# Software-pipelining the attention loop's side work: reciprocal-std, second layer norm, normalisation and slot evacuation spread over steps

A Trainium2 kernel in raw Bass, reviewed for correctness before it was run.

## The reference

~~~python
import numpy as np
import jax
import jax.numpy as jnp
def _softmax(x, axis=-1):
    return jax.nn.softmax(x, axis=axis)
def _gelu(x):
    return jax.nn.gelu(x, approximate=True)
def _silu(x):
    return jax.nn.silu(x)
def _sigmoid(x):
    return jax.nn.sigmoid(x)
def _layernorm(x, axis=-1, eps=1e-05):
    m = jnp.mean(x, axis=axis, keepdims=True)
    v = jnp.var(x, axis=axis, keepdims=True)
    return (x - m) / jnp.sqrt(v + eps)
def _scatter_add(tgt, idx, src, axis=0):
    return tgt.at[idx].add(src)
def _segment_sum(src, seg, n):
    return jax.ops.segment_sum(src, seg, n)
kernel_name = 'mk_flamingo_gated_d1_seqx_r2_4460f4'
def setup_inputs(seed: int=0):
    np.random.seed(seed)
    _w = jnp.asarray
    def _rec_inputs():
        import jax
        import jax.numpy as jnp
        _rk = jax.random.key(seed)
        x = -0.0002928 + 1 * jax.random.normal(jax.random.fold_in(_rk, 1), (4, 1024, 512), jnp.float32)
        _lenS = 1024 - jax.random.randint(jax.random.fold_in(_rk, 7), (4,), 0, max(1, 1024 // 4) + 1, jnp.int32)
        _lenS2 = 1024 - jax.random.randint(jax.random.fold_in(_rk, 8), (4,), 0, max(1, 1024 // 4) + 1, jnp.int32)
        _ctx_1024P = jax.random.normal(jax.random.fold_in(_rk, 11), (4, 16, 512), jnp.float32)
        _ctx_1024c = jax.random.dirichlet(jax.random.fold_in(_rk, 511), 0.3 * jnp.ones((16,), jnp.float32), (4, 1024))
        _ctx_1024t = jnp.einsum('bsk,bkd->bsd', _ctx_1024c, _ctx_1024P)
        _ctx_1024t = _ctx_1024t * jax.lax.rsqrt(jnp.mean(jnp.square(_ctx_1024t)) + 1e-12) * 0.953939
        ctx_1024 = -1.39393e-06 + 0.999914 * (_ctx_1024t + 0.3 * jax.random.normal(jax.random.fold_in(_rk, 611), (4, 1024, 512), jnp.float32))
        _g = jax.random.normal(jax.random.fold_in(_rk, 9001), (2, 1), jnp.float32)
        _g = jnp.sign(_g) * jnp.maximum(jnp.abs(_g), 1.0) + (_g == 0) * 1.0
        g_xattn = _g[0]
        g_ffn = _g[1]
        return (x, ctx_1024, g_xattn, g_ffn)
    x, ctx_1024, g_xattn, g_ffn = _rec_inputs()
    def _L0_xattn_setup():
        import jax, jax.numpy as jnp
        import numpy as np
        ROPE_BASE = 10000.0
        def rotate_half(x):
            d = x.shape[-1] // 2
            return jnp.concatenate([-x[..., d:], x[..., :d]], axis=-1)
        def rope_cos_sin(seq_len, head_dim, dtype=jnp.float32):
            inv_freq = 1.0 / ROPE_BASE ** (jnp.arange(0, head_dim, 2, dtype=jnp.float32) / head_dim)
            t = jnp.arange(seq_len, dtype=jnp.float32)
            freqs = jnp.outer(t, inv_freq)
            emb = jnp.concatenate([freqs, freqs], axis=-1)
            return (jnp.cos(emb).astype(dtype), jnp.sin(emb).astype(dtype))
        def alibi_slopes(num_heads):
            return jnp.asarray([2.0 ** (-8.0 * i / num_heads) for i in range(1, num_heads + 1)], dtype=jnp.float32)
        key = jax.random.key(seed)
        k1, k2, k3 = jax.random.split(key, 3)
        B, T, H = (2, 1024, 512)
        return {'q': jax.random.normal(k1, (B, T, H), dtype=jnp.float32), 'k': jax.random.normal(k2, (B, T, H), dtype=jnp.float32), 'v': jax.random.normal(k3, (B, T, H), dtype=jnp.float32), 'num_heads': 16}
    _L0_xattn_all = _L0_xattn_setup()
    _L0_xattn_in = {k: v for k, v in _L0_xattn_all.items() if k in ()}
    del _L0_xattn_all
    def _L0_ffn_setup():
        import jax, jax.numpy as jnp
        import numpy as np
        BLOCK = 32
        W_BITS = 4
        ACT_BITS = 16
        def act_qdq(x):
            qmax = 2.0 ** (ACT_BITS - 1) - 1.0
            scale = jnp.maximum(jnp.max(jnp.abs(x)) / qmax, 1e-12)
            return jnp.clip(jnp.round(x / scale), -qmax - 1.0, qmax) * scale
        def fixed_qdq_u16(x):
            scale = 1.0 / 65536.0
            return jnp.clip(jnp.round(x / scale), 0.0, 65535.0) * scale
        def lpbq_dequant(w):
            O, I = w.shape
            qmax = 2.0 ** (W_BITS - 1) - 1.0
            wb = w.reshape(O, I // BLOCK, BLOCK)
            s = jnp.maximum(jnp.max(jnp.abs(wb), axis=-1, keepdims=True) / qmax, 1e-12)
            wq = jnp.clip(jnp.round(wb / s), -qmax - 1.0, qmax) * s
            return wq.reshape(O, I)
        key = jax.random.key(seed)
        k1, k2, k3, k4 = jax.random.split(key, 4)
        B, S, H, I = (2, 2048, 512, 1536)
        x = jax.random.normal(k1, (B, S, H), jnp.float32)
        w_gate = jax.random.normal(k2, (I, H), jnp.float32) * 0.02
        w_up = jax.random.normal(k3, (I, H), jnp.float32) * 0.02
        w_down = jax.random.normal(k4, (H, I), jnp.float32) * 0.02
        return {'x': x, 'w_gate': w_gate, 'w_up': w_up, 'w_down': w_down}
    _L0_ffn_all = _L0_ffn_setup()
    _L0_ffn_in = {k: v for k, v in _L0_ffn_all.items() if k in ('w_gate', 'w_up', 'w_down')}
    del _L0_ffn_all
    return {'x': x, 'ctx_1024': ctx_1024, 'g_xattn': g_xattn, 'g_ffn': g_ffn, 'L0_ffn_w_gate': _L0_ffn_in['w_gate'], 'L0_ffn_w_up': _L0_ffn_in['w_up'], 'L0_ffn_w_down': _L0_ffn_in['w_down']}
def reference(x, ctx_1024, g_xattn, g_ffn, L0_ffn_w_gate, L0_ffn_w_up, L0_ffn_w_down):
    import jax
    import jax.numpy as jnp
    def _L0_xattn_ref(q, k, v, num_heads):
        import jax, jax.numpy as jnp
        import numpy as np
        ROPE_BASE = 10000.0
        def rotate_half(x):
            d = x.shape[-1] // 2
            return jnp.concatenate([-x[..., d:], x[..., :d]], axis=-1)
        def rope_cos_sin(seq_len, head_dim, dtype=jnp.float32):
            inv_freq = 1.0 / ROPE_BASE ** (jnp.arange(0, head_dim, 2, dtype=jnp.float32) / head_dim)
            t = jnp.arange(seq_len, dtype=jnp.float32)
            freqs = jnp.outer(t, inv_freq)
            emb = jnp.concatenate([freqs, freqs], axis=-1)
            return (jnp.cos(emb).astype(dtype), jnp.sin(emb).astype(dtype))
        def alibi_slopes(num_heads):
            return jnp.asarray([2.0 ** (-8.0 * i / num_heads) for i in range(1, num_heads + 1)], dtype=jnp.float32)
        B, T, H = q.shape
        nh = num_heads
        hd = H // nh
        q = q.reshape(B, T, nh, hd)
        k = k.reshape(B, T, nh, hd)
        v = v.reshape(B, T, nh, hd)
        cos, sin = rope_cos_sin(T, hd, q.dtype)
        cos = cos[None, :, None, :]
        sin = sin[None, :, None, :]
        q = q * cos + rotate_half(q) * sin
        k = k * cos + rotate_half(k) * sin
        rel = jnp.arange(T)[None, :] - jnp.arange(T)[:, None]
        bias = alibi_slopes(nh)[:, None, None] * rel.astype(q.dtype)
        scale = 1.0 / jnp.sqrt(jnp.asarray(hd, dtype=q.dtype))
        scores = jnp.einsum('bqhd,bkhd->bhqk', q, k) * scale + bias[None]
        attn = jax.nn.softmax(scores, axis=-1)
        out = jnp.einsum('bhqk,bkhd->bqhd', attn, v)
        return out.reshape(B, T, H)
    def _L0_ffn_ref(x, w_gate, w_up, w_down):
        import jax, jax.numpy as jnp
        import numpy as np
        BLOCK = 32
        W_BITS = 4
        ACT_BITS = 16
        def act_qdq(x):
            qmax = 2.0 ** (ACT_BITS - 1) - 1.0
            scale = jnp.maximum(jnp.max(jnp.abs(x)) / qmax, 1e-12)
            return jnp.clip(jnp.round(x / scale), -qmax - 1.0, qmax) * scale
        def fixed_qdq_u16(x):
            scale = 1.0 / 65536.0
            return jnp.clip(jnp.round(x / scale), 0.0, 65535.0) * scale
        def lpbq_dequant(w):
            O, I = w.shape
            qmax = 2.0 ** (W_BITS - 1) - 1.0
            wb = w.reshape(O, I // BLOCK, BLOCK)
            s = jnp.maximum(jnp.max(jnp.abs(wb), axis=-1, keepdims=True) / qmax, 1e-12)
            wq = jnp.clip(jnp.round(wb / s), -qmax - 1.0, qmax) * s
            return wq.reshape(O, I)
        x = act_qdq(x)
        up = act_qdq(x @ lpbq_dequant(w_up).T)
        gate = act_qdq(x @ lpbq_dequant(w_gate).T)
        sig = fixed_qdq_u16(jax.nn.sigmoid(gate))
        gate = act_qdq(gate * sig)
        o = act_qdq(gate * up)
        return o @ lpbq_dequant(w_down).T
    x = x + jnp.tanh(g_xattn[0]) * _L0_xattn_ref(_layernorm(x, axis=-1), ctx_1024, ctx_1024, 16)
    x = x + jnp.tanh(g_ffn[0]) * _L0_ffn_ref(_layernorm(x, axis=-1), L0_ffn_w_gate, L0_ffn_w_up, L0_ffn_w_down)
    return x
_drawn_inputs = setup_inputs
def setup_inputs(seed=0):
    import zlib
    import numpy as np
    out = dict(_drawn_inputs(seed))
    spreads = {}
    factors = {}
    for name, (base, spread) in spreads.items():
        noise = np.random.default_rng([zlib.crc32(name.encode()), seed]).standard_normal(out[name].shape)
        drawn = base * np.exp(spread * noise) if base else spread * noise
        out[name] = jnp.asarray(drawn.astype(out[name].dtype))
    for name, factor in factors.items():
        out[name] = (out[name] * factor).astype(out[name].dtype)
    return out
~~~

## The kernel before

This version passed the check below.

Parts that the change does not touch are left out, as marked.

~~~python
from contextlib import ExitStack
import concourse.bass as bass
import numpy as np
from concourse import mybir
ALU = mybir.AluOpType
ACT = mybir.ActivationFunctionType
AX = mybir.AxisListType
F32 = mybir.dt.float32
F32R = mybir.dt.float32r
F16 = mybir.dt.float16
I16 = mybir.dt.int16
U16 = mybir.dt.uint16
RMAX = bass.bass_isa.ReduceOp.max
B, T, H, NH, HD, I = 4, 1024, 512, 16, 32, 1536
N = B * T
NT = N // 128
OT = I // 128
CC = H // 128
NCH = N // 512
MAGIC = 12582912.0
QMAX = 32767.0
SCALE = float(np.float32(1.0) / np.sqrt(np.float32(HD)))
NQ = B * NH // 4
NHALF = 2 * NQ
LEAD = 3
class Program:
# ... lines 27 to 31 left out
    def sem(self, name):
        if name not in self.sems:
            self.sems[name] = self.ctx.enter_context(self.nc.semaphore(name))
            self.count[name] = 0
        return self.sems[name]
    def wait(self, eng, waits):
        for t in waits:
            if t is None:
                continue
            name, value = t
# ... lines 42 to 44 left out
            s = self.sems[name]
            self.q[eng].append(lambda e, s=s, value=value: e.wait_ge(s, value))
    def op(self, eng, fn, waits, sig=True):
        self.wait(eng, waits)
        if not sig:
            self.q[eng].append(fn)
            return None
        name = "s_" + eng
        s = self.sem(name)
        self.count[name] += 1
        self.q[eng].append(lambda e: fn(e).then_inc(s, 1))
        return (name, self.count[name])
    def dma(self, key, out, in_, *waits, eng="sp"):
        self.wait(eng, waits)
        s = self.sem("d_" + key)
        self.count["d_" + key] += 16
        self.q[eng].append(lambda e: e.dma_start(out, in_).then_inc(s, 16))
        return ("d_" + key, self.count["d_" + key])
    def barrier(self):
# ... lines 64 to 66 left out
    def mm(self, o, l, r, start, stop, *w, sig=False, skip=False):
        return self.op("pe", lambda e: e.matmul(o, l, r, start=start, stop=stop, skip_group_check=skip), w, sig)
    def tr(self, o, i, ident, *w, sig=False):
        return self.op("pe", lambda e: e.transpose(o, i, ident), w, sig)
    def act(self, o, i, f, *w, scale=1.0, bias=0.0):
        return self.op("act", lambda e: e.activation(o, i, f, bias=bias, scale=scale), w)
    def tt(self, eng, o, a, b, op, *w, sig=True):
        return self.op(eng, lambda e: e.tensor_tensor(o, a, b, op), w, sig)
    def ts(self, eng, o, a, s1, s2, op0, op1, *w, sig=True):
        if op1 is None:
            return self.op(eng, lambda e: e.tensor_scalar(o, a, s1, None, op0), w, sig)
        return self.op(eng, lambda e: e.tensor_scalar(o, a, s1, s2, op0, op1), w, sig)
    def stt(self, o, a, s, b, op0, op1, *w):
        return self.op("dve", lambda e: e.scalar_tensor_tensor(o, a, s, b, op0, op1), w)
    def maxabs(self, o, i, *w):
        return self.op("dve", lambda e: e.tensor_reduce(o, i, AX.X, ALU.max, apply_absolute_value=True), w)
    def rowmax(self, o, i, *w):
        return self.op("dve", lambda e: e.tensor_reduce(o, i, AX.X, ALU.max), w)
    def rowmin(self, o, i, *w):
        return self.op("dve", lambda e: e.tensor_reduce(o, i, AX.X, ALU.min), w)
    def product_max(self, o, a, b, acc, *w):
        return self.op("dve", lambda e: e.tensor_tensor_reduce(out=o, in0=a, in1=b, scale=1.0, scalar=0.0, op0=ALU.mult,
# ... lines 89 to 104 left out
def flamingo_block_kernel(nc, x, ctx_in, gx, gf, wg, wu, wd, cos_d, sin_d, id_d, bias_d, out):
    with ExitStack() as ctx:
        P = Program(nc, ctx)
        A = Arena(nc)
# ... lines 109 to 130 left out
def build(nc, ctx, P, A, x, ctx_in, gx, gf, wg, wu, wd, cos_d, sin_d, id_d, bias_d, out):
    x2_d = nc.dram_tensor("x2_scratch", (N, H), F32).ap()
    gate_d = nc.dram_tensor("gate_scratch", (OT, 128, N), F32).ap()
    up_d = nc.dram_tensor("up_scratch", (OT, 128, N), F32).ap()
    wt_d = [[nc.dram_tensor(f"wt{m}{j}_scratch", (128, OT, H), F16).ap() for j in range(2)] for m in range(3)]
# ... lines 136 to 140 left out
    quad = [ctx.enter_context(nc.psum_tensor(f"quad{i}", [128, 1024], F32)) for i in range(4)]
# ... lines 142 to 147 left out
    half = A("half", [128, 8], F32)
    mv1 = A("mv1", [128, NT, 2], F32)
    mv2 = A("mv2", [128, NT, 2], F32)
    rs1 = A("rs1", [128, NT], F32)
    rs2 = A("rs2", [128, NT], F32)
    nwt = [A(f"nwt{i}", [128, 8], F32) for i in range(4)]
    ymax = A("ymax", [128, NT], F32)
    red = [A(f"red{i}", [128, 1], F32) for i in range(12)]
    qs = A("qs", [128, 24], F32)
    wmx = A("wmx", [128, 12], F32)
    mxt = A("mxt", [128, 48], F32)
    mxg = A("mxg", [128, 48], F32)
    start_of_phase = A.at
    t_id = P.dma("id", ident[:, :], id_d)
    P.dma("g", gg[:, 0:1], gx.rearrange("(a n) -> a n", a=1).to_broadcast([128, 1]))
    t_g = P.dma("g", gg[:, 1:2], gf.rearrange("(a n) -> a n", a=1).to_broadcast([128, 1]))
    t_tg = P.act(tg[:, :], gg[:, :], ACT.Tanh, t_g)
    t_half = P.fill("pool", half[:, :], -0.5)
    NXL, NWL, NWQ, NP = 4, 3, 2, 4
    cos = A("cos", [128, 8, HD], F32)
    sin = A("sin", [128, 8, HD], F32)
    biasr = A("biasr", [32, T], F32R)
    ones = A("ones", [128, HD], F32)
    xg = [A(f"xg{i}", [128, 8, 128], F32) for i in range(3)]
    cg = [A(f"cg{i}", [128, 8, 128], F32) for i in range(3)]
    xn = A("xn", [128, 8, 128], F32)
    t1 = [A(f"t1{i}", [128, 8, 128], F32) for i in range(2)]
    t2 = A("t2", [128, 8, 128], F32)
    hi = [A(f"hi{i}", [128, T], F32R) for i in range(2)]
    lo = [A(f"lo{i}", [128, T], F32R) for i in range(2)]
    QA = [A(f"QA{i}", [128, 2 * T], F32R) for i in range(4)]
    KA = [A(f"KA{i}", [128, 2 * T], F32R) for i in range(4)]
    Pb = [A(f"P{i}", [128, 4, 512], F32) for i in range(NP)]
    Ps = [A(f"Ps{i}", [128, 4, 512], F32) for i in range(2)]
    numT = A("numT", [128, 512], F32)
    denT = A("denT", [128, 512], F32)
    rdn = [A(f"rdn{i}", [128, 4, 4], F32) for i in range(2)]
    x2s = [A(f"x2s{i}", [128, 8, 128], F32) for i in range(2)]
    cm = [A(f"cm{i}", [128, 2, 16], F32) for i in range(2)]
    crow = [A(f"crow{i}", [16, 128], F32R) for i in range(2)]
    st1 = [A(f"st1{i}", [128, 6], F32) for i in range(2)]
    st2 = A("st2", [128, 8, 4, 6], F32)
    rmx = A("rmx", [128, 8, 4], F32)
    rmn = A("rmn", [128, 8, 4], F32)
    ya = [A(f"ya{i}", [128, 8], F32) for i in range(4)]
    wsc = A("wsc", [128, 12 * 16], F32)
    wrc = A("wrc", [128, 12 * 16], F32)
    x_and_w = A.at
    xl = [A(f"xl{i}", [128, H], F32) for i in range(NXL)]
    A.at = x_and_w
    wl = [A(f"wl{i}", [128, 512], F32) for i in range(NWL)]
    wq = [A(f"wq{i}", [128, 512], F32) for i in range(NWQ)]
    wh = [[A(f"wh{i}{j}", [128, 512], F16) for j in range(2)] for i in range(2)]
    end_of_attention = A.at
    P.dma("cs", cos[:, :, :], cos_d)
    t_cs = P.dma("cs", sin[:, :, :], sin_d)
    t_ones = P.fill("pool", ones[:, :], 1.0)
    slot_free = [None] * 4
    slot_at = [0]
    def slot():
        k = slot_at[0] % 4
        slot_at[0] += 1
        return k, slotb[k]
    rstd_done = [None]
    def rstd(mv, rs, a, last):
        s = slice(8 * a, 8 * a + 8)
        t = P.ts("dve", nwt[0][:, :], mv[:, s, 1], 1e-5, None, ALU.add, None, last, rstd_done[0])
        t0 = P.tt("pool", nwt[1][:, :], nwt[0][:, :], half[:, :], ALU.pow, t, t_half)
        t = P.tt("dve", nwt[2][:, :], nwt[1][:, :], nwt[1][:, :], ALU.mult, t0)
        t = P.tt("dve", nwt[3][:, :], nwt[2][:, :], nwt[0][:, :], ALU.mult, t)
        t = P.ts("dve", nwt[2][:, :], nwt[3][:, :], -0.5, 1.5, ALU.mult, ALU.add, t)
        t = P.tt("dve", rs[:, s], nwt[1][:, :], nwt[2][:, :], ALU.mult, t)
        rstd_done[0] = t
        return t
    xl_free = [None] * NXL
    st_free = [None, None]
    t_rs1 = [None] * B
    t_xl = {}
    def ln1_steps(first, last):
        a, z = 8 * first, 8 * last
        for n in range(a, z + 2):
            if n < z:
                k = n % NXL
                t_xl[n] = P.dma(f"xl{k}", xl[k][:, :], x_rows[128 * n:128 * n + 128, :], xl_free[k])
            if n >= a + 2:
                m = n - 2
                t = P.op("dve", lambda e, m=m: e.bn_stats(st1[m % 2][:, :], xl[m % NXL][:, :]), [t_xl[m], st_free[m % 2]])
                xl_free[m % NXL] = t
                st_free[m % 2] = P.op("dve", lambda e, m=m: e.bn_aggr(mv1[:, m, :], st1[m % 2][:, :]), [t])
                if m % 8 == 7:
                    t_rs1[m // 8] = rstd(mv1, rs1, m // 8, st_free[m % 2])
            yield
    wl_free = [None] * NWL
    wq_free = [None] * NWQ
    wh_free = [[None] * 2, [None] * 2]
    sc_free = [None]
    t_w = [[None] * 4 for _ in range(3)]
    n_w = [0]
    def w_tile(m, k):
        if m < 2:
            return (wg, wu)[m][128 * k:128 * k + 128, :]
        return wd[128 * (k // 3):128 * (k // 3) + 128, 512 * (k % 3):512 * (k % 3) + 512]
    def weight_steps(m):
        loaded, scaled = {}, {}
        def load(k):
            j = n_w[0] % NWL
            n_w[0] += 1
            loaded[k] = (j, P.dma(f"wl{j}", wl[j][:, :], w_tile(m, k), wl_free[j], eng="act"))
        def rounded(k):
            j, t = loaded[k]
            c = k % NWQ
            blk = wl[j][:, :].rearrange("p (b e) -> p b e", e=32)
            rb = wrc[:, 16 * k:16 * k + 16].unsqueeze(2).to_broadcast([128, 16, 32])
            sb = wsc[:, 16 * k:16 * k + 16].unsqueeze(2).to_broadcast([128, 16, 32])
            t = P.tt("dve", blk, blk, rb, ALU.mult, t, t_rc)
            t = P.ts("dve", wl[j][:, :], wl[j][:, :], MAGIC, MAGIC, ALU.add, ALU.subtract, t)
            t = P.tt("pool", wq[c][:, :].rearrange("p (b e) -> p b e", e=32), blk, sb, ALU.mult, t, t_sc, wq_free[c])
            wl_free[j] = t
            scaled[k] = t
            sc_free[0] = t
        def rest(n, h, s, ps, th):
            tl = P.tt("dve", wh[h][1][:, :], ps[:, 0:512], wh[h][0][:, :], ALU.subtract, th, wh_free[h][1])
            slot_free[s] = tl
            for i, tw in ((0, th), (1, tl)):
                if m < 2:
                    dst, src = wt_d[m][i][:, n, :], wh[h][i][:, :]
                else:
                    ct, pc = n // 3, n % 3
                    dst = wt_d[m][i][:, 4 * pc:4 * pc + 4, 128 * ct:128 * ct + 128]
                    src = wh[h][i][:, :].rearrange("p (a n) -> p a n", a=4)
                wh_free[h][i] = P.dma(f"wh{h}{i}", dst, src, tw)
            t_w[m] = wh_free[0] + wh_free[1]
        for k in range(14):
            if k < 12:
                load(k)
            if k >= 2:
                j, t = loaded[k - 2]
                t = P.maxabs(wsc[:, 16 * (k - 2):16 * (k - 2) + 16], wl[j][:, :].rearrange("p (b e) -> p b e", e=32), t, sc_free[0])
                wl_free[j] = t
            yield
        t = P.ts("dve", wsc[:, :], wsc[:, :], 1.0 / 7.0, 1e-12, ALU.mult, ALU.max, t)
        t_rc = P.recip(wrc[:, :], wsc[:, :], t, sc_free[0])
        t_mx = P.rowmax(wmx[:, 4 * m:4 * m + 1], wsc[:, :], t)
        yield
        t_mx = P.op("pool", lambda e: e.partition_all_reduce(wmx[:, 4 * m + 1:4 * m + 2], wmx[:, 4 * m:4 * m + 1], 128, RMAX), [t_mx])
        load(0)
        yield
        load(1)
        yield
        t = P.ts("dve", wmx[:, 4 * m + 2:4 * m + 3], wmx[:, 4 * m + 1:4 * m + 2], 1.0 / 256.0, None, ALU.mult, None, t_mx)
        t = P.recip(wmx[:, 4 * m + 3:4 * m + 4], wmx[:, 4 * m + 2:4 * m + 3], t)
        t_sc = P.ts("dve", wsc[:, :], wsc[:, :], wmx[:, 4 * m + 3:4 * m + 4], None, ALU.mult, None, t)
        for k in range(14):
            if k + 2 < 12:
                load(k + 2)
            late = []
            if k >= 2:
                n = k - 2
                c, h = n % NWQ, n % 2
                s, ps = slot()
                for a in range(4):
                    tp = P.tr(ps[:, 128 * a:128 * a + 128], wq[c][:, 128 * a:128 * a + 128], ident[:, :],
                              scaled[n], slot_free[s], t_id, sig=a == 3)
                wq_free[c] = tp
                th = P.act(wh[h][0][:, :], ps[:, 0:512], ACT.Copy, tp, wh_free[h][0])
                late.append(lambda: rest(n, h, s, ps, th))
            if k < 12:
                late.append(lambda: rounded(k))
            yield lambda: [f() for f in late]
    t_load = [None] * NQ
    xg_free = [None] * 3
    cg_free = [None] * 3
    t_rope = [[None, None] for _ in range(NQ)]
    xn_free = [None]
    t1_free = [None, None]
    t2_free = [None]
    hi_free = [None, None]
    def load_quad(p):
        b, g, k = p // 4, p % 4, p % 3
        c = slice(128 * g, 128 * g + 128)
        tb = P.dma(f"cg{k}", cg[k][:, :, :], cr[b, :, :, c], cg_free[k])
        ta = P.dma(f"xg{k}", xg[k][:, :, :], xr[b, :, :, c], xg_free[k])
        t_load[p] = (ta, tb)
    def normalize(p):
        b, k = p // 4, p % 3
        for i in range(8):
            n = 8 * b + i
            t = P.ts("dve", xn[:, i, :], xg[k][:, i, :], mv1[:, n, 0:1], rs1[:, n:n + 1], ALU.subtract, ALU.mult,
                     t_load[p][0], t_rs1[b], xn_free[0])
        return t
    def rope(p, w, ts_):
        src = cg[p % 3] if w else xn
        v = src[:, :, :].rearrange("p i (h d) -> p i h d", d=HD)
        o1 = t1[w][:, :, :].rearrange("p i (h d) -> p i h d", d=HD)
        o2 = t2[:, :, :].rearrange("p i (h d) -> p i h d", d=HD)
        cb = cos[:, :, :].unsqueeze(2).to_broadcast([128, 8, 4, HD])
        sb = sin[:, :, :].unsqueeze(2).to_broadcast([128, 8, 4, HD])
        ta = P.tt("pool", o1, v, cb, ALU.mult, ts_, t_cs, t1_free[w])
        yield
        P.tt("pool", o2[:, :, :, 0:16], v[:, :, :, 16:32], sb[:, :, :, 0:16], ALU.mult, t2_free[0])
        tb = P.tt("pool", o2[:, :, :, 16:32], v[:, :, :, 0:16], sb[:, :, :, 16:32], ALU.mult)
        yield
        t = P.tt("pool", t1[w][:, :, :], t1[w][:, :, :], t2[:, :, :], ALU.add, ta, tb)
        t2_free[0] = t
        if w == 0:
            xn_free[0] = tb
        t_rope[p][w] = t
        yield
    t_hl = [[None, None] for _ in range(NQ)]
    def transposed(p, w, half):
        s, ps = slot()
        for i in range(4):
            tp = P.tr(ps[:, 128 * i:128 * i + 128], t1[w][:, 4 * half + i, :], ident[:, :], t_rope[p][w], slot_free[s], t_id, sig=i == 3)
        if half:
            t1_free[w] = tp
        c = slice(512 * half, 512 * half + 512)
        th = P.act(hi[w][:, c], ps, ACT.Copy, tp, hi_free[w])
        def later():
            slot_free[s] = tl = P.tt("dve", lo[w][:, c], ps, hi[w][:, c], ALU.subtract, th, hi_free[w])
            t_hl[p][w] = (th, tl)
        return later
    buf_free = [None] * 4
    t_stack = [[None, None] for _ in range(NQ)]
    def stack(p):
        (qh, ql), (kh, kl) = t_hl[p]
        for j in range(2):
            k = 2 * (p % 2) + j
            h0 = 4 * (p % 4) + 2 * j
            for a in range(2):
                r = slice(32 * (2 * j + a), 32 * (2 * j + a) + 32)
                c = slice(a * T, a * T + T)
                for w, dst, rows in ((0, QA[k], ((hi, qh), (hi, qh), (lo, ql))), (1, KA[k], ((hi, kh), (lo, kl), (hi, kh)))):
                    for n, (src, ts_) in enumerate(rows):
                        P.dma(f"st{k}", dst[32 * n:32 * n + 32, c].bitcast(F32), src[w][r, :].bitcast(F32), ts_, buf_free[k])
            for i in range(2):
                t = P.dma(f"st{k}", KA[k][96 + i:97 + i, :].bitcast(F32).rearrange("a (h t) -> a h t", h=2),
                          biasr[16 * i + h0:16 * i + h0 + 2, :].bitcast(F32), t_bias, *t_aux[k])
            t_stack[p][j] = t
        for w in range(2):
            hi_free[w] = t_stack[p][1]
    cm_free = [None, None]
    crow_free = [None, None]
    t_max = [None] * NHALF
    t_c = [None] * NHALF
    def max_step(H, n):
        p, qc, c, h, qt = H // 2, H % 2, n % 2, n // 2 % 4, n // 8
        j, a = h // 2, h % 2
        k = 2 * (p % 2) + j
        q0 = a * T + 512 * qc + 128 * qt
        sl, ps = slot()
        tp = P.mm(ps, QA[k][0:98, q0:q0 + 128], KA[k][0:98, a * T + 512 * c:a * T + 512 * c + 512], True, True,
                  slot_free[sl], t_stack[p][j], *t_aux[k], sig=True)
        t = P.rowmax(cm[H % 2][:, c, 4 * h + qt:4 * h + qt + 1], ps, tp, cm_free[H % 2])
        slot_free[sl] = t
        if n == 31:
            t = P.tt("dve", cm[H % 2][:, 0, :], cm[H % 2][:, 0, :], cm[H % 2][:, 1, :], ALU.max, t)
        t_max[H] = t
    def row_of_maxima(H):
        p, qc, k = H // 2, H % 2, H % 2
        sl, ps = slot()
        tp = P.mm(ps[0:16, 0:128], cm[k][:, 0, :], ident[:, :], True, True, slot_free[sl], t_max[H], t_id, sig=True)
        cm_free[k] = tp
        t = P.act(crow[k][:, :], ps[0:16, 0:128], ACT.Copy, tp, crow_free[k], scale=-1.0)
# ... lines 411 to 423 left out
    def scores(H, kt, h, pb):
        p, qc, j, a = H // 2, H % 2, h // 2, h % 2
        k = 2 * (p % 2) + j
        tp = P.mm(score[a], KA[k][0:99, a * T + 128 * kt:a * T + 128 * kt + 128],
                  QA[k][0:99, a * T + 512 * qc:a * T + 512 * qc + 512], True, True, S_free[a], t_c[H], sig=True)
        t = P.act(Pb[pb][:, h, :], score[a], ACT.Exp, tp, *P_free[pb], scale=SCALE)
        S_free[a] = t
        if qc == 1 and kt == 7:
            buf_free[k] = tp
        return t
    def pair_sum(H, n, b0, b1, t0, t1_):
        t_sum[(H, n)] = P.tt("pool", Ps[n % 2][:, :, :], Pb[b0][:, :, :], Pb[b1][:, :, :], ALU.add, t0, t1_, Ps_free[n % 2])
        for k in (b0, b1):
            P_free[k] = P_free[k] + (t_sum[(H, n)],)
# ... lines 438 to 440 left out
    def pv_step(H, kt, pb, te):
        p, qc = H // 2, H % 2
        for h in range(4):
            tp = P.mm(num[32 * h:32 * h + 32, :], cg[p % 3][:, kt, 32 * h:32 * h + 32], Pb[pb][:, h, :], kt == 0, kt == 7,
                      num_free[0], te, t_load[p][1], sig=h == 3)
        P_free[pb] = P_free[pb] + (tp,)
        t_num[0] = tp
    def den_step(H, kt, pb, te):
        p, qc = H // 2, H % 2
        if kt % 2 == 1 and kt > 1:
            n = (kt - 3) // 2
            for h in range(4):
                td = P.mm(den[32 * h:32 * h + 32, :], ones[:, :], Ps[n % 2][:, h, :], n == 0, False,
                          den_free[0], t_sum[(H, n)], t_ones, sig=h == 3)
            Ps_free[n % 2] = td
        if kt >= 6:
            for h in range(4):
                tp = P.mm(den[32 * h:32 * h + 32, :], ones[:, :], Pb[pb][:, h, :], False, kt == 7, sig=h == 3)
            P_free[pb] = (tp,)
        if kt == 7:
            if qc == 1:
                cg_free[p % 3] = tp
            num_free[0] = t_numT[H] = P.act(numT[:, :], num, ACT.Copy, t_num[0], numT_free[0])
            den_free[0] = t_denT[H] = P.act(denT[:, :], den, ACT.Copy, tp, denT_free[0])
    x2s_free = [(), ()]
    rdn_free = [None, None]
    t_x2 = {}
    t_store = [None] * NQ
    t_rdn = [None, None]
    def post_den(H):
        qc = H % 2
        sl, ps = slot()
        for i in range(4):
            tp = P.tr(ps[:, 128 * i:128 * i + 128], denT[:, 128 * i:128 * i + 128], ident[:, :], slot_free[sl], t_denT[H], sig=i == 3)
        denT_free[0] = tp
        def later():
            d = ps.rearrange("p (i c) -> p i c", c=128)
            slot_free[sl] = t = P.recip(rdn[qc][:, :, :], d[:, :, 0::32], tp, rdn_free[qc])
            t_rdn[qc] = P.ts("dve", rdn[qc][:, :, :], rdn[qc][:, :, :], tg[:, 0:1], None, ALU.mult, None, t, t_tg)
        return later
    def post_num(H):
        p, qc = H // 2, H % 2
        b, g, k = p // 4, p % 4, p % 3
        y = x2s[p % 2][:, 4 * qc:4 * qc + 4, :]
        sl, ps = slot()
        for i in range(4):
            tp = P.tr(ps[:, 128 * i:128 * i + 128], numT[:, 128 * i:128 * i + 128], ident[:, :], slot_free[sl], t_numT[H], sig=i == 3)
        numT_free[0] = tp
        def later():
            v = ps.rearrange("p (i h d) -> p i h d", i=4, d=HD)
            t = P.tt("dve", y.rearrange("p i (h d) -> p i h d", d=HD), v,
                     rdn[qc][:, :, :].unsqueeze(3).to_broadcast([128, 4, 4, HD]), ALU.mult, tp, t_rdn[qc], *x2s_free[p % 2])
            slot_free[sl] = t
            rdn_free[qc] = t
            t_x2[H] = P.tt("pool", y, y, xg[k][:, 4 * qc:4 * qc + 4, :], ALU.add, t)
            if qc == 1:
                xg_free[k] = t_x2[H]
                t_store[p] = P.dma(f"x2s{p % 2}", x2r[b, :, :, 128 * g:128 * g + 128], x2s[p % 2][:, :, :], t_x2[H - 1], t_x2[H])
        return later
    st2_free = [None]
    t_st2 = [None]
    def post_stats(p, part):
        g, y = p % 4, x2s[p % 2]
        if part < 2:
            for i in range(4 * part, 4 * part + 4):
                t = P.op("dve", lambda e, i=i: e.bn_stats(st2[:, i, g, :], y[:, i, :]), [t_x2[2 * p], t_x2[2 * p + 1], st2_free[0]])
        elif part == 2:
            t = P.rowmax(rmx[:, :, g], y[:, :, :], t_x2[2 * p + 1], st2_free[0])
        else:
            t = P.rowmin(rmn[:, :, g], y[:, :, :], t_x2[2 * p + 1], st2_free[0])
            x2s_free[p % 2] = (t, t_store[p])
        t_st2[0] = t
    t_ym = [None]
    ya_free = [None]
    def ln2(b):
        s = slice(8 * b, 8 * b + 8)
        for i in range(8):
            t = P.op("dve", lambda e, i=i: e.bn_aggr(mv2[:, 8 * b + i, :], st2[:, i, :, :].rearrange("p g s -> p (g s)")), [t_st2[0]])
        ta = P.rowmax(ya[0][:, :], rmx[:, :, :], t_st2[0], ya_free[0])
        tb = P.rowmin(ya[1][:, :], rmn[:, :, :], t_st2[0])
        st2_free[0] = tb
        tr = rstd(mv2, rs2, b, t)
        t = P.tt("dve", ya[2][:, :], ya[0][:, :], mv2[:, s, 0], ALU.subtract, ta, t)
        t = P.tt("dve", ya[3][:, :], mv2[:, s, 0], ya[1][:, :], ALU.subtract, tb)
        t = P.tt("dve", ya[0][:, :], ya[2][:, :], ya[3][:, :], ALU.max, t)
        t = P.tt("dve", ymax[:, s], ya[0][:, :], rs2[:, s], ALU.mult, t, tr)
        ya_free[0] = t
        t_ym[0] = t
    def side():
        for i in range(NWL):
            wl_free[i] = xl_free[i]
        wq_free[0] = xl_free[NWL]
        for m in range(3):
            yield from weight_steps(m)
    def prepare(p):
        yield from rope(p, 1, t_load[p][1])
        yield from rope(p, 0, normalize(p))
    load_quad(0)
    for _ in rope(0, 1, t_load[0][1]):
        pass
    for _ in ln1_steps(0, 1):
        pass
    for _ in rope(0, 0, normalize(0)):
        pass
    load_quad(1)
    load_quad(2)
    t = P.dma("bias", Pb[NP - 1][0:32, 0:2, :].rearrange("p a n -> p (a n)"), bias_d)
    t_bias = P.copy("dve", biasr[:, :], Pb[NP - 1][0:32, 0:2, :].rearrange("p a n -> p (a n)"), t)
    P_free[NP - 1] = (t_bias,)
    t_aux = []
    for i in range(4):
        t_aux.append([P.fill("dve", QA[i][96:128, :].bitcast(F32), 1.0), P.fill("dve", KA[i][96:128, :].bitcast(F32), 1.0)])
    for i in range(4):
        transposed(0, 1 - i // 2, i % 2)()
    stack(0)
    for _ in prepare(1):
        pass
    jobs = [ln1_steps(1, B), side()]
    def side_step():
        while jobs:
            try:
                return next(jobs[0])
            except StopIteration:
                jobs.pop(0)
    def finish(f):
        if f is not None:
            f()
    prev = None
    pending = []
    for g in range(-8 - LEAD, 8 * NHALF + 10):
        hf, s = g // 8, g % 8
        m = g + 8 + LEAD
        p, qc = hf // 2, hf % 2
        inside = 0 <= hf < NHALF
        if hf >= 0 and qc == 0 and s == 4 and 3 <= p + 2 < NQ:
            load_quad(p + 2)
        if hf >= 0 and qc == 0 and s == 6 and p + 2 < NQ:
            while t_rs1[(p + 2) // 4] is None:
                finish(side_step())
            pending.append(prepare(p + 2))
        if pending and next(pending[0], True):
            pending.pop(0)
        if g == -5:
            for i in range(4):
                transposed(1, 1 - i // 2, i % 2)()
            stack(1)
        if hf >= 0 and qc == 0 and s == 0 and 0 < p < NQ - 1:
            stack(p + 1)
        hm, im = m // 8, m % 8
        maxima = 0 <= hm < NHALF
        if maxima:
            max_step(hm, 4 * im)
        if inside:
            pb = n_step[0] % NP
            n_step[0] += 1
            te = [scores(hf, s, 0, pb), scores(hf, s, 1, pb)]
        if maxima:
            max_step(hm, 4 * im + 1)
        if im == 1 and 1 <= hm <= NHALF:
            row_of_maxima(hm - 1)
        if prev is not None:
            pv_step(*prev)
        if maxima:
            max_step(hm, 4 * im + 2)
        if inside:
            te += [scores(hf, s, 2, pb), scores(hf, s, 3, pb)]
        later = None
        if hf >= 0 and qc == 1 and s >= 4 and p + 2 < NQ:
            later = transposed(p + 2, 1 - (s - 4) // 2, s % 2)
        elif s == 2 and 1 <= hf <= NHALF:
            later = post_den(hf - 1)
        elif s == 3 and 1 <= hf <= NHALF:
            later = post_num(hf - 1)
        elif hf >= 0:
            later = side_step()
        if maxima:
            max_step(hm, 4 * im + 3)
        finish(later)
        if prev is not None:
            den_step(*prev)
        if inside:
            P_free[pb] = ()
            if s in (1, 3, 5):
                pair_sum(hf, s // 2, prev[2], pb, prev[3], te[3])
            prev = (hf, s, pb, te[3])
        else:
            prev = None
        if qc == 0 and 1 <= p <= NQ and s in (4, 5, 6, 7):
            post_stats(p - 1, s - 4)
        if qc == 1 and s == 0 and 1 <= p <= NQ and p % 4 == 0:
            ln2(p // 4 - 1)
    while jobs:
        finish(side_step())
    gq_at = A.end - 2 * OT * N
    gq = nc.alloc_sbuf_tensor_at("gq", [128, OT, N], I16, offset=gq_at)
    Wg = [nc.alloc_sbuf_tensor_at(f"Wg{i}", [128, OT, H], F16, offset=A.end - (2 - i) * 2 * OT * H) for i in range(2)]
    A.at = start_of_phase
    x_hi = A("x_hi", [128, CC, N], F16)
    x_lo = A("x_lo", [128, CC, N], F16)
    NEV, GW = 3, 1024
    ev = [A(f"ev{i}", [128, GW], F32) for i in range(NEV)]
    after_x = A.at
    NXF = 4
    xf = [A(f"xf{i}", [128, H], F32) for i in range(NXF)]
    assert A.at <= gq_at
    n_red, n_qs = [0], [0]
    def scalar():
        k = n_qs[0]
        n_qs[0] += 1
        return qs[:, k:k + 1]
    def global_max(src, *w):
        a, b = red[2 * n_red[0]], red[2 * n_red[0] + 1]
        n_red[0] += 1
        t = P.rowmax(a[:, :], src, *w)
        t = P.op("pool", lambda e: e.partition_all_reduce(b[:, :], a[:, :], 128, RMAX), [t])
        return b, t
    def quant_scale(b, f, t, *w):
        s, r = scalar(), scalar()
        if f is None:
            t = P.ts("dve", s, b[:, :], 1.0 / QMAX, 1e-12, ALU.mult, ALU.max, t)
            t = P.recip(r, s, t)
            return s, r, t
        v, r0 = scalar(), scalar()
        t = P.ts("dve", v, b[:, :], f, 1.0 / QMAX, ALU.mult, ALU.mult, t, *w)
        t = P.ts("dve", s, v, 1e-12, None, ALU.max, None, t)
        t = P.recip(r0, s, t)
        t = P.tt("dve", r, r0, f, ALU.mult, t)
        return s, r, t
    end = [(n, v) for n, v in P.count.items()]
    for i in range(2):
        t_wg = P.dma("Wg", Wg[i][:, :, :], wt_d[0][i], *end)
    b0, t = global_max(ymax[:, :], t_ym[0])
    sx, rx, t_sx = quant_scale(b0, None, t)
    fg = scalar()
    fu = scalar()
    P.tt("dve", fg, sx, wmx[:, 2:3], ALU.mult, t_sx)
    t_f = P.tt("dve", fu, sx, wmx[:, 6:7], ALU.mult)
    xf_free = [None] * NXF
    t_xf = {}
    t_xt = {}
    t_x = [None] * NT
    xq_free = [None, None]
    def load_x(n):
        k = n % NXF
        t_xf[n] = P.dma(f"xf{k}", xf[k][:, :], x2_d[128 * n:128 * n + 128, :], xf_free[k], *end)
    def quant_x(n):
        k = n % NXF
        t = P.ts("dve", xf[k][:, :], xf[k][:, :], mv2[:, n, 0:1], rs2[:, n:n + 1], ALU.subtract, ALU.mult, t_xf[n])
        t_xt[n] = P.ts("dve", xf[k][:, :], xf[k][:, :], rx, MAGIC, ALU.mult, ALU.add, t, t_sx)
    def split_x(n):
        k = n % NXF
        z = n % 2
        ps = quad[3][:, 512 * z:512 * z + 512]
        for a in range(4):
            tp = P.tr(ps[:, 128 * a:128 * a + 128], xf[k][:, 128 * a:128 * a + 128], ident[:, :], t_xt[n], xq_free[z], *end, sig=a == 3)
        xf_free[k] = tp
        src = ps.rearrange("p (a n) -> p a n", a=4)
        c = slice(128 * n, 128 * n + 128)
        th = P.act(x_hi[:, :, c], src, ACT.Copy, tp, bias=-MAGIC)
        tl = P.stt(x_lo[:, :, c], src, MAGIC, x_hi[:, :, c], ALU.subtract, ALU.subtract, th)
        xq_free[z] = tl
        t_x[n] = tl
# ... lines 703 to 705 left out
    def project(W, tw, wslot, ot, cp, dst_d, nq):
        z, e = n_ev[0] % nq, n_ev[0] % NEV
        n_ev[0] += 1
        for h in range(2):
            c0 = 1024 * cp + 512 * h
            mms = [(W[0], x_hi, c) for c in range(CC)] + [(W[0], x_lo, c) for c in range(CC)] + [(W[1], x_hi, c) for c in range(CC)]
            for n, (w_, x_, c) in enumerate(mms):
                tp = P.mm(quad[z][:, 512 * h:512 * h + 512], w_[:, wslot, 128 * c:128 * c + 128], x_[:, c, c0:c0 + 512],
                          n == 0, n == 11, q_free[z], tw, t_x[c0 // 128 + 3], sig=n == 11)
# ... lines 715 to 744 left out
    NGT, NSG = 3, 2
# ... lines 746 to 764 left out
    def sigmoid(n, *w):
        k = n % NSG
        t = P.act(sgm[k][:, :], view(n), ACT.Sigmoid, t_gq[n], sgm_free[k], t_sg, scale=sg)
        t = P.ts("dve", sgq[k][:, :], sgm[k][:, :], 65536.0, 65535.0, ALU.mult, ALU.min, t, sgq_free[k])
        sgm_free[k] = t
        return t
# ... lines 771 to 797 left out
    for ot in range(OT):
        if ot + 1 < OT:
            load_wu(ot + 1)
        for cp in range(4):
            tp, m, t_ud[(ot, cp)] = project(Wu[ot % 2], t_wu[ot % 2], 0, ot, cp, up_d, 4)
            for n in (2 * step, 2 * step + 1):
                if n < 48:
                    if n + 2 < 48:
                        load_gate(n + 2)
                    ta = gate_a(n)
                else:
                    if n == 48:
                        b2, t = global_max(mxg[:, :], ta)
                        s2, r2, t_r2 = quant_scale(b2, f2, t, t_f2)
                    gate_b(n - 48, r2, t_r2)
# ... lines 813 to 819 left out
    NUF, NUQ = 4, 2
# ... lines 821 to 828 left out
    NXR = 3
# ... lines 830 to 867 left out
    fo = scalar()
    t_fo = P.tt("dve", fo, s2, su, ALU.mult)
    so, ro, t_so = quant_scale(bo, fo, t, t_fo)
    fin = scalar()
    t_fin = P.ts("dve", fin, so, wmx[:, 10:11], tg[:, 1:2], ALU.mult, ALU.mult, t_so)
    def make_o(n):
# ... lines 874 to 882 left out
        t = P.act(oh[c][:, ot, :], oq[n % 2][:, :], ACT.Copy, t, o_free[c])
        t = P.tt("dve", ol_[c][:, ot, :], oq[n % 2][:, :], oh[c][:, ot, :], ALU.subtract, t, o_free[c])
        oq_free[n % 2] = t
        t_o[(ch, ot)] = t
# ... lines 887 to 918 left out
_INS = ['x', 'ctx_1024', 'g_xattn', 'g_ffn', 'L0_ffn_w_gate', 'L0_ffn_w_up', 'L0_ffn_w_down']
# ... lines 920 to 933 left out
def kernel(**inputs):
    import numpy as _np
    import concourse.bacc as _bacc
    from concourse import mybir as _mybir
    from concourse.bass_utils import run_bass_kernel_spmd as _run
    nc = _bacc.Bacc("TRN2", target_bir_lowering=False, num_devices=1)
    arrays, args = {}, []
    given = {n: _np.ascontiguousarray(inputs[n]) for n in _INS}
    for name, a in {**given, **constants()}.items():
        arrays[f"in_{name}_dram"] = a
        args.append(nc.dram_tensor(f"in_{name}_dram", a.shape, _mybir.dt.from_np(a.dtype), kind="ExternalInput").ap())
    args.append(nc.dram_tensor("out_0_dram", (B, T, H), _mybir.dt.float32, kind="ExternalOutput").ap())
# ... lines 946 to 949 left out
~~~

## The change

The change keeps VectorE from stalling in the attention loop. `rstd` and `ln2` become generators, so the wait for the GpSimd `pow` is covered by other steps. `normalize` is cut into pieces interleaved with the RoPE of the context, and all pending tasks advance once per step. The evacuation half of each transposition (`later`) moves from the end of its own step into the middle of the next, so the PSUM data is ready when VectorE reaches it.

~~~diff
--- before.py
+++ after.py
@@ -212,14 +212,16 @@
     def rstd(mv, rs, a, last):
         s = slice(8 * a, 8 * a + 8)
         t = P.ts("dve", nwt[0][:, :], mv[:, s, 1], 1e-5, None, ALU.add, None, last, rstd_done[0])
         t0 = P.tt("pool", nwt[1][:, :], nwt[0][:, :], half[:, :], ALU.pow, t, t_half)
+        yield
+        yield
         t = P.tt("dve", nwt[2][:, :], nwt[1][:, :], nwt[1][:, :], ALU.mult, t0)
         t = P.tt("dve", nwt[3][:, :], nwt[2][:, :], nwt[0][:, :], ALU.mult, t)
+        yield
         t = P.ts("dve", nwt[2][:, :], nwt[3][:, :], -0.5, 1.5, ALU.mult, ALU.add, t)
-        t = P.tt("dve", rs[:, s], nwt[1][:, :], nwt[2][:, :], ALU.mult, t)
-        rstd_done[0] = t
-        return t
+        rstd_done[0] = P.tt("dve", rs[:, s], nwt[1][:, :], nwt[2][:, :], ALU.mult, t)
+        return rstd_done[0]
     xl_free = [None] * NXL
     st_free = [None, None]
     t_rs1 = [None] * B
     t_xl = {}
@@ -234,9 +236,9 @@
                 t = P.op("dve", lambda e, m=m: e.bn_stats(st1[m % 2][:, :], xl[m % NXL][:, :]), [t_xl[m], st_free[m % 2]])
                 xl_free[m % NXL] = t
                 st_free[m % 2] = P.op("dve", lambda e, m=m: e.bn_aggr(mv1[:, m, :], st1[m % 2][:, :]), [t])
                 if m % 8 == 7:
-                    t_rs1[m // 8] = rstd(mv1, rs1, m // 8, st_free[m % 2])
+                    t_rs1[m // 8] = yield from rstd(mv1, rs1, m // 8, st_free[m % 2])
             yield
     wl_free = [None] * NWL
     wq_free = [None] * NWQ
     wh_free = [[None] * 2, [None] * 2]
@@ -327,11 +329,11 @@
         c = slice(128 * g, 128 * g + 128)
         tb = P.dma(f"cg{k}", cg[k][:, :, :], cr[b, :, :, c], cg_free[k])
         ta = P.dma(f"xg{k}", xg[k][:, :, :], xr[b, :, :, c], xg_free[k])
         t_load[p] = (ta, tb)
-    def normalize(p):
+    def normalize(p, first, last):
         b, k = p // 4, p % 3
-        for i in range(8):
+        for i in range(first, last):
             n = 8 * b + i
             t = P.ts("dve", xn[:, i, :], xg[k][:, i, :], mv1[:, n, 0:1], rs1[:, n:n + 1], ALU.subtract, ALU.mult,
                      t_load[p][0], t_rs1[b], xn_free[0])
         return t
@@ -513,35 +515,39 @@
     t_ym = [None]
     ya_free = [None]
     def ln2(b):
         s = slice(8 * b, 8 * b + 8)
+        ta = P.rowmax(ya[0][:, :], rmx[:, :, :], t_st2[0], ya_free[0])
+        tb = P.rowmin(ya[1][:, :], rmn[:, :, :], t_st2[0])
         for i in range(8):
             t = P.op("dve", lambda e, i=i: e.bn_aggr(mv2[:, 8 * b + i, :], st2[:, i, :, :].rearrange("p g s -> p (g s)")), [t_st2[0]])
-        ta = P.rowmax(ya[0][:, :], rmx[:, :, :], t_st2[0], ya_free[0])
-        tb = P.rowmin(ya[1][:, :], rmn[:, :, :], t_st2[0])
-        st2_free[0] = tb
-        tr = rstd(mv2, rs2, b, t)
+        st2_free[0] = t
+        yield
+        tr = yield from rstd(mv2, rs2, b, t)
         t = P.tt("dve", ya[2][:, :], ya[0][:, :], mv2[:, s, 0], ALU.subtract, ta, t)
         t = P.tt("dve", ya[3][:, :], mv2[:, s, 0], ya[1][:, :], ALU.subtract, tb)
         t = P.tt("dve", ya[0][:, :], ya[2][:, :], ya[3][:, :], ALU.max, t)
         t = P.tt("dve", ymax[:, s], ya[0][:, :], rs2[:, s], ALU.mult, t, tr)
         ya_free[0] = t
         t_ym[0] = t
+        yield
     def side():
         for i in range(NWL):
             wl_free[i] = xl_free[i]
         wq_free[0] = xl_free[NWL]
         for m in range(3):
             yield from weight_steps(m)
     def prepare(p):
-        yield from rope(p, 1, t_load[p][1])
-        yield from rope(p, 0, normalize(p))
+        for i, _ in enumerate(rope(p, 1, t_load[p][1])):
+            t = normalize(p, 3 * i, min(3 * i + 3, 8))
+            yield
+        yield from rope(p, 0, t)
     load_quad(0)
     for _ in rope(0, 1, t_load[0][1]):
         pass
     for _ in ln1_steps(0, 1):
         pass
-    for _ in rope(0, 0, normalize(0)):
+    for _ in rope(0, 0, normalize(0, 0, 8)):
         pass
     load_quad(1)
     load_quad(2)
     t = P.dma("bias", Pb[NP - 1][0:32, 0:2, :].rearrange("p a n -> p (a n)"), bias_d)
@@ -564,9 +570,9 @@
                 jobs.pop(0)
     def finish(f):
         if f is not None:
             f()
-    prev = None
+    prev, later = None, None
     pending = []
     for g in range(-8 - LEAD, 8 * NHALF + 10):
         hf, s = g // 8, g % 8
         m = g + 8 + LEAD
@@ -577,10 +583,11 @@
         if hf >= 0 and qc == 0 and s == 6 and p + 2 < NQ:
             while t_rs1[(p + 2) // 4] is None:
                 finish(side_step())
             pending.append(prepare(p + 2))
-        if pending and next(pending[0], True):
-            pending.pop(0)
+        for task in list(pending):
+            if next(task, task) is task:
+                pending.remove(task)
         if g == -5:
             for i in range(4):
                 transposed(1, 1 - i // 2, i % 2)()
             stack(1)
@@ -595,8 +602,9 @@
             n_step[0] += 1
             te = [scores(hf, s, 0, pb), scores(hf, s, 1, pb)]
         if maxima:
             max_step(hm, 4 * im + 1)
+        finish(later)
         if im == 1 and 1 <= hm <= NHALF:
             row_of_maxima(hm - 1)
         if prev is not None:
             pv_step(*prev)
@@ -614,9 +622,8 @@
         elif hf >= 0:
             later = side_step()
         if maxima:
             max_step(hm, 4 * im + 3)
-        finish(later)
         if prev is not None:
             den_step(*prev)
         if inside:
             P_free[pb] = ()
@@ -627,11 +634,15 @@
             prev = None
         if qc == 0 and 1 <= p <= NQ and s in (4, 5, 6, 7):
             post_stats(p - 1, s - 4)
         if qc == 1 and s == 0 and 1 <= p <= NQ and p % 4 == 0:
-            ln2(p // 4 - 1)
+            pending.append(ln2(p // 4 - 1))
+    finish(later)
     while jobs:
         finish(side_step())
+    for task in pending:
+        for _ in task:
+            pass
     gq_at = A.end - 2 * OT * N
     gq = nc.alloc_sbuf_tensor_at("gq", [128, OT, N], I16, offset=gq_at)
     Wg = [nc.alloc_sbuf_tensor_at(f"Wg{i}", [128, OT, H], F16, offset=A.end - (2 - i) * 2 * OT * H) for i in range(2)]
     A.at = start_of_phase
~~~

## The check

The check is the build for the chip, then a run in the instruction-level simulator with its race detector on. The run must end, and the outputs must be finite and agree with the reference within bounds. The ways it can end:

A. it passes
B. a data race: two accesses to the same memory (SBUF, PSUM or DRAM) that nothing orders, a PSUM bank conflict among them
C. a semaphore race: a wait that different increments can meet, or an increment or clear that is not ordered with a wait and can change what the wait sees
D. deadlock or hang: instructions wait on each other for ever, whether the build finds the cycle, the simulator stops, or the run times out
E. NaN or inf turns up in an output or on the way
F. wrong values: finite, but they differ from the reference by more than the check allows
G. a read of memory that was never written or still holds another tile's data, or an access out of bounds
H. the build refuses the kernel: no space, an operand or instruction that the hardware rules do not allow, or a check of the builder such as low-precision accumulation
I. the chip stops the program with an error

## The review, before the run

Every wait names a token already emitted, and each engine runs its queue in emission order, so a cycle of waits cannot form. The danger is a consumer that picks up a token before the deferred producer has stored it. Moving `finish(later)` is therefore the riskiest edit.

**PSUM slots: safe, with no margin.** After `later` takes slot k, three `slot()` calls follow: `max_step(hm, 4 * im + 3)`, then the next step's `4 * im` and `4 * im + 1`. `finish(later)` then runs before the fourth call returns to slot k.

**Closures in `weight_steps`: safe.** `lambda: rest(n, h, s, ps, th)` binds late, but `finish(later)` runs before the next `side_step()` changes those locals. `wl_free`, `wq_free` and `wh_free` are set in time.

**`nwt` shared by two generators: safe.** `ln1_steps(1, B)` needs 26 + 9 = 35 steps. The side steps in halves 0 to 7 number 8+2+6+2+6+2+6+2 = 34, so it ends at g=64. The first `ln2` starts at g=73, and successive `ln2` tasks are 64 steps apart.

**`ln2` reordering: safe.** `st2_free[0] = t` is the last `bn_aggr`, after both row reductions on the same engine. The next `post_stats` is at g=84. The last `ln2` is appended at g=264 and drained before `end` is computed.

**`prepare`: safe.** RoPE yields three times, giving rows 0–3, 3–6 and 6–8. `t_rope[p][0]` is still set at s=3, before `transposed` needs it at s=6.

**`post_den` to `post_num`: safe.** `t_rdn` is stored in the middle of s=3 and used at s=4. `post_stats` reads `t_x2` at the end of s=4, after it is stored.

**`stack(p + 1)` at the top of s=0: not safe.** It reads `t_hl[p + 1]`, which is stored only inside `transposed`'s `later`.
- Take p=1, g=16, where `stack(2)` runs. The last half, `transposed(2, 0, 1)`, is called at g=15. Its `later` used to finish in g=15 and now finishes in g=16, after `stack(2)`.
- `t_hl[2][0]` therefore still holds the tokens of half 0. The DMAs read whole rows `src[w][r, :]` of `hi[0]` and `lo[0]`, columns 512–1023 included.
- The ACT copy into `hi[0][:, 512:1024]` was emitted at g=15, and no wait on the SP queue covers it. `buf_free` is a PE token from `scores`, ahead of the transposes that feed this copy. That is an unordered write and read.
- The subtraction into `lo[0][:, 512:1024]` has not been emitted yet, so the DMAs can take quad 1's low parts. It then waits on `hi_free[0]`, now `t_stack[2][1]`. That token counts only `st1`, so the `st0` reads of `lo[0]` have no direct wait against this write.
- For the ACT copy into `hi[0]`, DMA order gives no help. The Trainium skill's DMA page says that the completion semaphore is the ordering a kernel author has.

**`load_quad(p + 2)` at the top of s=4: not safe.**
- It overwrites `xg[(p + 2) % 3]`, the buffer of quad p-1, under `xg_free[k]`.
- That buffer's last reader is `P.tt("pool", y, y, xg[k][:, 4 * qc:4 * qc + 4, :], ALU.add, t)` in `post_num(2p - 1)`'s `later`. It is created at s=3 and now finished in the middle of s=4.
- At g=20, `load_quad(3)` sees `xg_free[0]` as `None`. The preceding `cg` load waits on a PE token from g=16, which does not cover the GpSimd add. The load races with the residual read and may replace the residual with another quad's data. This repeats for every later quad.

The old placement finished `later` one step before each of these consumers. The diff moves neither `stack` nor `load_quad`. The stale data would be finite, so wrong values are the second possibility if the detector does not report the race.

Least trust: `stack(p + 1)` at s=0 against the deferred `t_hl` store, then `load_quad` against `xg_free`.

Chances: A 4%, B 87%, C 1%, D 1%, E 1%, F 4%, G 1%, H 1%, I 0%.

Forecast: B

## The result

The version failed with a data race.

~~~text
RaceCondition: Single-core race (core 0)
WRITE(hi0_92) without proper synchronization with prior op READ(hi0_92) that updates d_st0 to 256, but this WRITE only waited on d_st0 >= 224. The prior op is SDMA packets on HWDGE queue of SP (qSPDynamicHW) engines 0,1,2,3,4,5,6,7,8,9,10,11,12,13,14,15 (#99 on engine 0).
Prior Instruction I-311 :  SP DMACopy out=[dt.float32@QA0_96_set+65536:[[2048, 32], [1, 1024]]] in=[dt.float32@hi0_92_set:[[1024, 32], [1, 1024]]] queue=qSPDynamicHW mode=Copy oob_is_err=True cce_op=AluOpType.bypass single_packet=False ant_dge_precooked=False  update:S[d_st0]+=16
Current Instruction I-17599 : ACT Activation wait:S[s_pe]>=210 out=[dt.float32r@hi0_92_set+512:[[1024, 128], [1, 512]]] in=[dt.float32@quad1_set+512:[[1024, 128], [1, 512]], 0, 1, 0] func=ActivationFunctionType.Copy  update:S[s_act]++1
~~~

## The repair

A later version passed the same check. Against the failing version:

~~~diff
--- before.py
+++ after.py
@@ -317,19 +317,19 @@
                 late.append(lambda: rounded(k))
             yield lambda: [f() for f in late]
     t_load = [None] * NQ
     xg_free = [None] * 3
     cg_free = [None] * 3
     t_rope = [[None, None] for _ in range(NQ)]
     xn_free = [None]
     t1_free = [None, None]
     t2_free = [None]
-    hi_free = [None, None]
+    hi_free = [(), ()]
     def load_quad(p):
         b, g, k = p // 4, p % 4, p % 3
         c = slice(128 * g, 128 * g + 128)
         tb = P.dma(f"cg{k}", cg[k][:, :, :], cr[b, :, :, c], cg_free[k])
         ta = P.dma(f"xg{k}", xg[k][:, :, :], xr[b, :, :, c], xg_free[k])
         t_load[p] = (ta, tb)
     def normalize(p, first, last):
         b, k = p // 4, p % 3
         for i in range(first, last):
@@ -357,21 +357,21 @@
         yield
     t_hl = [[None, None] for _ in range(NQ)]
     def transposed(p, w, half):
         s, ps = slot()
         for i in range(4):
             tp = P.tr(ps[:, 128 * i:128 * i + 128], t1[w][:, 4 * half + i, :], ident[:, :], t_rope[p][w], slot_free[s], t_id, sig=i == 3)
         if half:
             t1_free[w] = tp
         c = slice(512 * half, 512 * half + 512)
-        th = P.act(hi[w][:, c], ps, ACT.Copy, tp, hi_free[w])
+        th = P.act(hi[w][:, c], ps, ACT.Copy, tp, *hi_free[w])
         def later():
-            slot_free[s] = tl = P.tt("dve", lo[w][:, c], ps, hi[w][:, c], ALU.subtract, th, hi_free[w])
+            slot_free[s] = tl = P.tt("dve", lo[w][:, c], ps, hi[w][:, c], ALU.subtract, th, *hi_free[w])
             t_hl[p][w] = (th, tl)
         return later
     buf_free = [None] * 4
     t_stack = [[None, None] for _ in range(NQ)]
     def stack(p):
         (qh, ql), (kh, kl) = t_hl[p]
         for j in range(2):
             k = 2 * (p % 2) + j
             h0 = 4 * (p % 4) + 2 * j
@@ -380,19 +380,19 @@
                 c = slice(a * T, a * T + T)
                 for w, dst, rows in ((0, QA[k], ((hi, qh), (hi, qh), (lo, ql))), (1, KA[k], ((hi, kh), (lo, kl), (hi, kh)))):
                     for n, (src, ts_) in enumerate(rows):
                         P.dma(f"st{k}", dst[32 * n:32 * n + 32, c].bitcast(F32), src[w][r, :].bitcast(F32), ts_, buf_free[k])
             for i in range(2):
                 t = P.dma(f"st{k}", KA[k][96 + i:97 + i, :].bitcast(F32).rearrange("a (h t) -> a h t", h=2),
                           biasr[16 * i + h0:16 * i + h0 + 2, :].bitcast(F32), t_bias, *t_aux[k])
             t_stack[p][j] = t
         for w in range(2):
-            hi_free[w] = t_stack[p][1]
+            hi_free[w] = t_stack[p]
     cm_free = [None, None]
     crow_free = [None, None]
     t_max = [None] * NHALF
     t_c = [None] * NHALF
     def max_step(H, n):
         p, qc, c, h, qt = H // 2, H % 2, n % 2, n // 2 % 4, n // 8
         j, a = h // 2, h % 2
         k = 2 * (p % 2) + j
         q0 = a * T + 512 * qc + 128 * qt
@@ -572,44 +572,44 @@
         if f is not None:
             f()
     prev, later = None, None
     pending = []
     for g in range(-8 - LEAD, 8 * NHALF + 10):
         hf, s = g // 8, g % 8
         m = g + 8 + LEAD
         p, qc = hf // 2, hf % 2
         inside = 0 <= hf < NHALF
-        if hf >= 0 and qc == 0 and s == 4 and 3 <= p + 2 < NQ:
-            load_quad(p + 2)
-        if hf >= 0 and qc == 0 and s == 6 and p + 2 < NQ:
-            while t_rs1[(p + 2) // 4] is None:
-                finish(side_step())
-            pending.append(prepare(p + 2))
-        for task in list(pending):
-            if next(task, task) is task:
-                pending.remove(task)
         if g == -5:
             for i in range(4):
                 transposed(1, 1 - i // 2, i % 2)()
             stack(1)
-        if hf >= 0 and qc == 0 and s == 0 and 0 < p < NQ - 1:
-            stack(p + 1)
         hm, im = m // 8, m % 8
         maxima = 0 <= hm < NHALF
         if maxima:
             max_step(hm, 4 * im)
         if inside:
             pb = n_step[0] % NP
             n_step[0] += 1
             te = [scores(hf, s, 0, pb), scores(hf, s, 1, pb)]
         if maxima:
             max_step(hm, 4 * im + 1)
         finish(later)
+        if hf >= 0 and qc == 0 and s == 4 and 3 <= p + 2 < NQ:
+            load_quad(p + 2)
+        if hf >= 0 and qc == 0 and s == 6 and p + 2 < NQ:
+            while t_rs1[(p + 2) // 4] is None:
+                finish(side_step())
+            pending.append(prepare(p + 2))
+        for task in list(pending):
+            if next(task, task) is task:
+                pending.remove(task)
+        if hf >= 0 and qc == 0 and s == 0 and 0 < p < NQ - 1:
+            stack(p + 1)
         if im == 1 and 1 <= hm <= NHALF:
             row_of_maxima(hm - 1)
         if prev is not None:
             pv_step(*prev)
         if maxima:
             max_step(hm, 4 * im + 2)
         if inside:
             te += [scores(hf, s, 2, pb), scores(hf, s, 3, pb)]
         later = None
~~~

## Which parts matter

Each of these was run through the same check:

- only the part of the repair at lines 326 to 326 (from `hi_free = [None, None]`) of the failing version: was refused by the build ("ValueError: not enough values to unpack (expected 2, got 0) /   line 366, in transposed: th = P.act(hi[w][:, c], ps, ACT.Copy, tp, hi_free[w]) /   line 72, in act: return self.op("act", lambda e: e.activation(o, i, f, bias=bias, scale=scale), w)")
- only the part of the repair at lines 594 to 595 (from `if hf >= 0 and qc == 0 and s == 0 and 0 < p < NQ - 1:`) of the failing version: failed with a data race ("RaceCondition: Single-core race (core 0) / READ(xg0_82) without proper synchronization with prior op WRITE(xg0_82) that updates d_xg0 to 32, but this READ only waited on d_xg0 >= 16. The prior op is SDMA packets on HWDGE queue of SP (qSPDynamicHW) engines 0,1,2,3,4,5,6,7,8,9,10,11,12,13,14,15 (#99 on engine 0). / Prior Instruction I-310 :  SP DMACopy out=[dt.float32@xg0_82_set:[[1024, 128], [128, 8], [1, 128]]] in=[dt.float32@in_x_dram_set+384:[[512, 128], [65536, 8], [1, 128]]] queue=qSPDynamicHW mode=Copy oob_is_err=True cce_op=AluOpType.bypass single_")
- only the part of the repair at lines 607 to 607 (from `if im == 1 and 1 <= hm <= NHALF:`) of the failing version: failed with a data race ("RaceCondition: Single-core race (core 0) / WRITE(t11_90) without proper synchronization with prior op WRITE(t11_90) which is Pool instruction #28, but this WRITE is only synchronized with Pool instructions through #25. / Prior Instruction I-22060 :  PL TensorTensor wait:S[d_cg2]>=16 out=[dt.float32@t11_90_set:[[1024, 128], [1, 1024]]] in=[dt.float32@cg2_87_set:[[1024, 128], [1, 1024]], dt.float32@cos_78_set:[[256, 128], [32, 8], [0, 4], [1, 32]]] op=AluOpType.mult  update:S[s_pool]++1")
- the repair without its part at lines 366 to 368 (from `th = P.act(hi[w][:, c], ps, ACT.Copy, tp, hi_free[w])`) of the failing version: was refused by the build ("ValueError: not enough values to unpack (expected 2, got 0) /   line 366, in transposed: th = P.act(hi[w][:, c], ps, ACT.Copy, tp, hi_free[w]) /   line 72, in act: return self.op("act", lambda e: e.activation(o, i, f, bias=bias, scale=scale), w)")
- the repair without its part at lines 389 to 389 (from `hi_free[w] = t_stack[p][1]`) of the failing version: was refused by the build ("ValueError: too many values to unpack (expected 2) /   line 366, in transposed: th = P.act(hi[w][:, c], ps, ACT.Copy, tp, *hi_free[w]) /   line 72, in act: return self.op("act", lambda e: e.activation(o, i, f, bias=bias, scale=scale), w)")
- the repair without its part at lines 581 to 589 (from `if hf >= 0 and qc == 0 and s == 4 and 3 <= p + 2 < NQ:`) of the failing version: failed with a data race ("RaceCondition: Single-core race (core 0) / WRITE(t11_90) without proper synchronization with prior op WRITE(t11_90) which is Pool instruction #28, but this WRITE is only synchronized with Pool instructions through #25. / Prior Instruction I-21654 :  PL TensorTensor wait:S[d_cg2]>=16 out=[dt.float32@t11_90_set:[[1024, 128], [1, 1024]]] in=[dt.float32@cg2_87_set:[[1024, 128], [1, 1024]], dt.float32@cos_78_set:[[256, 128], [32, 8], [0, 4], [1, 32]]] op=AluOpType.mult  update:S[s_pool]++1")

## Why

**The fault.** The change moved `finish(later)` from the end of each step into the middle of the next. Two consumers at the top of the step, `stack(p + 1)` at s=0 and `load_quad(p + 2)` at s=4, stayed where they were. They read tokens that a `later` closure stores.

**The message, counted out.**
- One `stack` issues 14 DMAs per j: 2 × 2 × 3 row copies and 2 bias rows. That is 224 increments, so `stack(0)` leaves `d_st0` at 224.
- The only DMA that takes `d_st0` to 256 is the second one of `stack(2)`. It copies `hi[0]` rows 0–31, all 1024 columns, into `QA[0]` rows 32–63, as the printed offset 65536 = 32 × 2048 says.
- The writer waits for `s_pe` >= 210. Signalled PE operations up to the copy of `transposed(2, 0, 1)` at g=15 are 8 early transposes, 107 `max_step`, 64 `scores`, 3 `row_of_maxima`, 15 `pv_step`, 7 in `den_step`, 2 `post_*` and 4 `transposed`. They make 210, if the left-out lines (411–423 and 438–440 among them) add none.

So `transposed(2, 0, 1)` emits the ACT copy into columns 512–1023 at g=15, and its `later` would store `t_hl[2][0]`. At the top of g=16 `stack(2)` reads `t_hl[2][0]`, which still holds the tokens of half 0. `finish(later)` comes after that. The DMA waits only for half 0 and for `buf_free[0]`, a PE token from `scores` issued before the transposes. It read `hi0` before the copy wrote it, so the detector names the DMA as the prior op.

**The second race.** The run that only deletes the `stack` call at lines 594 to 595 fails on `xg0`: a read that waited for `d_xg0` >= 16 against the load that takes it to 32. Each `load_quad` into `xg[0]` adds 16, so that load is `load_quad(3)`, and source offset 384 = 3 × 128 agrees. `normalize(3)` would wait for 32. The code leaves the residual add of `post_num(1)`, made at s=3 and finished in s=4, as the reader. The printed text is cut off before it names the reading instruction.

**What the repair does.** It places `load_quad`, the `prepare` and `pending` block, and `stack` after `finish(later)`. Then `t_hl[p + 1]` and `xg_free[k]` are stored before they are read, and the DMAs receive the right waits. This is a cure, because the missing dependency is restored.

The `hi_free` lines cannot cure the printed race by themselves. They make later writes wait for both `stack` tokens, while here the read lacked a wait on a write already emitted. By the code they look redundant after the move. `max_step` makes PE wait for `t_stack[p][0]` before the next `transposed` of `hi`, and the ACT copy waits for that PE.

**What the part runs settle.** The three that touch only some of the `hi_free` lines were refused over unpacking, so they show only that those lines belong together. The two `t11` races come from keeping the old block beside the new one. `prepare` is then appended twice, and two `rope` generators write `t1[1]`. They say nothing of the original fault.

**Not settled.** No run has the move without the `hi_free` lines, or all the `hi_free` lines without the move. The smallest repair the code supports is to move only `stack` and `load_quad` below `finish(later)` (not run). Moving the `prepare` and `pending` block is tied to neither race by reading, and no run separates it.

## On a chip

Yes: by the code, the deferred subtraction into `lo[0][:, 512:1024]` waits for `hi_free[0]`, by then `stack(2)`'s own `d_st1` token, so the j=1 copies must take quad 1's low parts. The `hi` copy and the residual load would depend on timing, since, as the Trainium skill's page "DMA: Bandwidth & Descriptors" says, a DMA's semaphore waits happen on the issuing sequencer before dispatch, and no wait there covers either pair. No chip run is shown.

## The review in hindsight

The forecast was right, and so was the cause. The deciding step was asking, for each token, whether the deferred producer still stores it before its consumer reads it: "`later` used to finish in g=15 and now finishes in g=16, after `stack(2)`". From that it named the tensor, the columns, the DMAs and the reason `buf_free` gives no cover, and the tool reported exactly that pair.

Its second suspicion, `load_quad(3)` at g=20 against the residual read, shows up in the run without the `stack` call, as the race on `xg0`.

One point was put too weakly. The review says the DMAs "can take quad 1's low parts". Since `later` reads `hi_free[0]` when it is called, after `stack(2)` has replaced it, the subtraction waits for the j=1 copies of `stack(2)`. Those copies must therefore read the old low parts.

## What to carry to other kernels

When the second half of a task is deferred by a step, list every token and free-marker it stores, and check that each reader in the emitting program still comes after the store. A reader that picks up an older token, or a `None` that `wait` skips, can build without complaint, as here, and wait for too little. Look at the top of the next iteration first: here both `stack` and `load_quad` stood there, and removing one call only exposed the race of the other.
